# A change to a kernel

A Trainium2 kernel in raw Bass. Each change is traced through the code before it is run; then its result is given, and at the end why.

## The inputs

From the reference program:

~~~python
kernel_name = 'mk_metaformer_d1_conv_nchw128_570e5f'
~~~

The reference program's inputs, by name, type and shape:

~~~text
x: float32 [32, 128, 110, 110]
L0_conv_conv_w: float32 [1, 128, 7, 7]
L0_conv_conv_b: float32 [1]
L0_conv_bn_g: float32 [1]
L0_conv_bn_b: float32 [1]
L0_conv_bn_m: float32 [1]
L0_conv_bn_v: float32 [1]
L0_conv_w_qkv: float32 [384, 128]
L0_conv_b_qkv: float32 [384]
L0_conv_w_o: float32 [128, 128]
L0_conv_b_o: float32 [128]
L0_conv_ln1_g: float32 [128]
L0_conv_ln1_b: float32 [128]
L0_conv_w1: float32 [256, 128]
L0_conv_b1: float32 [256]
L0_conv_w2: float32 [128, 256]
L0_conv_b2: float32 [128]
L0_conv_ln2_g: float32 [128]
L0_conv_ln2_b: float32 [128]
L0_ffn_gate_w: float32 [64, 128]
L0_ffn_gate_b: float32 [64]
L0_ffn_weight1: float32 [64, 129, 512]
L0_ffn_weight2: float32 [64, 513, 128]
~~~

## The kernel

This version passes the check below. Parts that the changes do not touch are left out, as marked.

~~~python
import numpy as np
import concourse.bass as bass
from concourse import mybir
from contextlib import ExitStack
F32 = mybir.dt.float32
BF16 = mybir.dt.bfloat16
U32 = mybir.dt.uint32
ALU = mybir.AluOpType
ACT = mybir.ActivationFunctionType
AX = mybir.AxisListType
C = 128
H = 110
NPIX = H * H
# ... lines 14 to 16 left out
KTOK = 768
NCH = KTOK // 128
HALF = KTOK // 2
# ... lines 20 to 22 left out
E = 64
TOPE = 8
HID = 512
MAPS = NTAP + E
ROWS = NPIX + KTOK
# ... lines 28 to 34 left out
BR = 22
AR = 11
NA = H // AR
YD = 3
LG = 28
DVE_PER, ACT_PER = 800, 20
C_ID, C_ONE, C_LT, C_SH = 0, 128, 256, 384
# ... lines 42 to 47 left out
NCONST = C_RAMP + 7
# ... lines 49 to 72 left out
        self.eng, self.it, self.products = eng, it, {}
    def times(self, per):
        if per not in self.products:
# ... lines 76 to 78 left out
class Own:
    def __init__(self, eng, sem, k, per, before=0):
        self.eng, self.sem, self.per, self.before, self.n = eng, sem, per, before, 0
        self.times = k.times if isinstance(k, Round) else lambda per: k * per
    def step(self, ins):
        ins.then_inc(self.sem, 1)
        self.n += 1
    def wait(self):
        self.eng.wait_ge(self.sem, self.times(self.per) + (self.before + self.n))
    def link(self, ins):
        self.step(ins)
        self.wait()
    def pad(self):
        assert self.n < self.per, self.n
        self.eng.sem_inc(self.sem, self.per - self.n)
# ... lines 94 to 104 left out
def hold(eng, sem):
    eng.sem_inc(sem, 1)
def token_phase(nc, B, io, scr, outer):
    ctx = ExitStack()
    with ctx:
        def sb(name, shape, dt=F32):
            return ctx.enter_context(nc.sbuf_tensor(name, shape, dt))
        sem = outer["sem"]
        K = outer["K"]
        lists = outer["lists"]
# ... lines 115 to 117 left out
        table = scr["table"]
        logits = scr["logits"]
# ... lines 120 to 152 left out
        pix, stok, qtok, sd, rs, bh = [sb(n, [128, 6]) for n in ("pix", "stok", "qtok", "sd", "rs", "bh")]
        pixi = sb("pixi", [128, 6], U32)
        mv = sb("mv", [128, 6, 2])
        bs = sb("bs", [128, 6, 6])
# ... lines 157 to 165 left out
        OE = [sb(f"OE{i}", [128, HALF]) for i in range(2)]
# ... lines 167 to 176 left out
        XG, XP = [pmem[:, 768 * i:768 * (i + 1)].rearrange("p (c n) -> p c n", c=NCH) for i in (0, 1)]
# ... lines 178 to 201 left out
        S = {n: sem(n) for n in names}
        def at(k, per, n):
            return k[0].times(per) + (k[1] * per + n)
# ... lines 205 to 223 left out
        EQ_AT, SEL_AT = 38, 44
        YACT_AT = range(10, 34)
        block = ctx.enter_context(nc.Block())
# ... lines 227 to 241 left out
            def load(k, t):
                n = LAST_GROUP[t - 2] if t >= 2 else LAST_GROUP[t + NX - 2] - GROUPS
                sp.wait_ge(S["rows_ready"], at(k, GROUPS, GROUPS + n))
                m, row = CHUNK_ROWS[t], sum(CHUNK_ROWS[:t])
                sp.dma_start(XR[t % 2][:, 0:m * H],
                             io["x"][bass.ds(number(k), 1), :, row * H:(row + m) * H].rearrange("a c n -> (a c) n")
                             ).then_inc(x_in[t % 2], 16)
            def one(kd, ka, nxt):
                if kd is not None:
                    for t in range(2, NX):
                        load(kd, t)
                    for b in range(5):
                        if b < YD:
                            sp.wait_ge(S["y_rows"], at(kd, YD, b + 1))
                        else:
                            sp.wait_ge(S["y_rows_act"], at(kd, 5 - YD, b - YD + 1))
                        sp.dma_start(table[bass.ds(kd[0].times(ROWS) + b * BR * H, BR * H), :].rearrange("(h w) c -> w h c", w=H),
                                     XT[:, b * BR:(b + 1) * BR, :]).then_inc(S["y_stored"], 16)
                        sp.dma_start(scr["current"][b * BR * H:(b + 1) * BR * H, :].rearrange("(h w) c -> w h c", w=H),
                                     XT[:, b * BR:(b + 1) * BR, :]).then_inc(S["y_stored"], 16)
                if nxt is not None:
                    load(nxt, 0)
                    load(nxt, 1)
                if ka is not None:
                    sp.wait_ge(S["x1_ready"], at(ka, 1, 1))
                    sp.dma_start(table[bass.ds(ka[0].times(ROWS) + (NPIX - ROWS), KTOK), :].rearrange("(t p) c -> p t c", p=128),
                                 X1[:, :, :]).then_inc(S["tok_stored"], 16)
                    sp.wait_ge(S["sel_lg_ready"], at(ka, 1, 1))
                    sp.dma_start(logits[bass.ds(number(ka), 1), :, NPIX:ROWS].rearrange("a e n -> (a e) n"), LS
                                 ).then_inc(S["sel_lg_stored"], 16)
# ... lines 272 to 286 left out
        def _(pool):
            def one(it, kd, ka):
# ... lines 289 to 307 left out
                if kd is not None:
# ... lines 309 to 315 left out
                    for b in range(5):
                        rows = slice(b * BR, (b + 1) * BR)
# ... lines 318 to 336 left out
        def _(act):
            a_ = nc.scalar
# ... lines 339 to 341 left out
            def one(it, kd, ka):
                own = Own(act, act_own, it, ACT_PER)
# ... lines 344 to 350 left out
                def turned(ps, n):
# ... lines 352 to 356 left out
                def gate_logits(first, last):
                    for q in range(first, last):
# ... lines 359 to 366 left out
                        if q % 2:
                            rows = 8 if b < 13 else 6
# ... lines 369 to 381 left out
                if ka is not None:
                    turned(PS[0], 1)
                    act.wait_ge(S["qkv_ps"], at(ka, 3, 1))
                    a_.activation(F[0].rearrange("p (a n) -> p a n", a=2), halves(PS[1]), ACT.Identity, bias=bna[:, 3:4],
                                  scale=0.25).then_inc(S["qk_copied"], 1)
# ... lines 387 to 395 left out
                for n in range(48):
                    if kd is not None and n == GELU_AT:
                        act.wait_ge(S["conv_ready"], at(kd, 1, 1))
                        own.link(a_.activation(t0[:, :], PO[0][0:H, 0:H], ACT.Gelu, bias=bna[0:H, 2:3], scale=bna[0:H, 1:2]))
                        a_.activation(imp[:, :], t0[:, :], ACT.Exp, scale=-1.0).then_inc(S["gelu_exp_ready"], 1)
                    if kd is not None and n == SD2_AT:
                        act.wait_ge(S["var2_ready"], at(kd, 1, 1))
                        a_.activation(t0[:, :], gsc[:, :], ACT.Sqrt, bias=eps[0:H, 1:2]).then_inc(S["sd2_ready"], 1)
                    if kd is not None and n in YACT_AT:
                        first = YD * BR + (n - YACT_AT[0]) * (H - YD * BR) // len(YACT_AT)
                        last = YD * BR + (n + 1 - YACT_AT[0]) * (H - YD * BR) // len(YACT_AT)
# ... lines 407 to 412 left out
                    a_.activation(PR[n % 4][:, :, :], halves(PS[n % 2]), ACT.Exp).then_inc(S["exp_done"], 1)
# ... lines 414 to 433 left out
                if ka is not None:
# ... lines 435 to 437 left out
                    a_.activation(LS.rearrange("p (a n) -> p a n", a=2), halves(PS[0])[0:E], ACT.Identity,
                                  bias=bcol[0:E, 4:5]).then_inc(S["sel_lg_ready"], 1)
                own.pad()
            def heads_out(act, ka, g):
# ... lines 442 to 444 left out
                a_.activation(OE[g % 2][:, :], PD[g % 2][:, 0:HALF], ACT.Copy).then_inc(S["o_copied"], 1)
# ... lines 446 to 449 left out
        def _(dve):
# ... lines 451 to 460 left out
            dve.sem_inc(pool_ready, 1)
# ... lines 462 to 472 left out
            dve.sem_inc(S["setup_done"], 1)
            def one(it, kd, ka):
                own = Own(dve, dve_own, it, DVE_PER, before=DVE_PER)
# ... lines 476 to 481 left out
                def stats(src):
                    for c in range(NCH):
                        step(v.bn_stats(bs[:, c, :], src[:, c, :]))
                    own.wait()
# ... lines 486 to 492 left out
                def tokens():
# ... lines 494 to 496 left out
                    dve.wait_ge(S["tokens_in"], at(ka, 192, 192))
# ... lines 498 to 501 left out
                    own.wait()
# ... lines 503 to 510 left out
                    dve.sem_inc(S["qk_split"], 1)
# ... lines 512 to 526 left out
                def variance():
                    own.wait()
# ... lines 529 to 535 left out
                    v.tensor_tensor(var[:, :], var[:, :], t0[:, :], ALU.add).then_inc(S["var_ready"], 1)
                def scale_maps():
                    dve.wait_ge(S["sd_ready"], at(kd, 1, 1))
# ... lines 539 to 560 left out
                def search(i):
# ... lines 562 to 568 left out
                    v.tensor_reduce(cnt[:, 0:m], cmpb[:, 0:m, :], AX.X, ALU.add).then_inc(S["cnt_ready"], 1)
# ... lines 570 to 574 left out
                def masks():
                    step(v.tensor_scalar(eqx[:, 0:H], imp[:, :], thr[:, 0:1], None, ALU.is_equal))
                    link(v.tensor_scalar(gt[:, :], imp[:, :], thr[:, 0:1], None, ALU.is_gt))
                    v.tensor_reduce(eqx[:, H:H + 1], gt[:, :], AX.X, ALU.add).then_inc(S["eq_ready"], 1)
# ... lines 579 to 587 left out
                def list_operands():
# ... lines 589 to 607 left out
                    own.wait()
                    dve.sem_inc(S["ranks_ready"], 1)
# ... lines 610 to 616 left out
                def read_list():
# ... lines 618 to 625 left out
                    v.tensor_copy(lists[:, bass.ds(kd[0].times(6), 6)], pix[:, :]).then_inc(S["rows_known"], 1)
                def norm_stats(n):
                    stats(U)
                    dve.sem_inc(S["u_var"], 1)
                def norm(gi, n):
# ... lines 631 to 634 left out
                    own.wait()
# ... lines 636 to 650 left out
                for n in range(48):
                    if A:
                        dve.wait_ge(S["max_ps"], at(ka, 48, n + 1))
                        v.tensor_reduce(mx[:, n:n + 1], halves(PS[n % 2]), AX.XY, ALU.max).then_inc(S["max_read"], 1)
# ... lines 655 to 660 left out
                if A:
# ... lines 662 to 666 left out
                    v.tensor_tensor(m3[:, 2, :], mr[:, :], m3[:, 1, :], ALU.subtract).then_inc(S["max_split"], 1)
# ... lines 668 to 703 left out
                if A:
# ... lines 705 to 710 left out
                    dve.sem_inc(S["tokens_ready"], 1)
# ... lines 712 to 715 left out
        def _(pe):
            t = nc.tensor
            pe.sem_inc(S["rows_ready"], GROUPS)
            pe.wait_ge(wloaded, NLOADS * 16)
            t.matmul(PO[0][:, 0:MAPS], K[:, C_ONE:C_ONE + 128], WG[:, :], start=True, stop=True).then_inc(wsummed, 1)
            pe.wait_ge(S["setup_done"], 1)
            def one(it, kd, ka):
# ... lines 723 to 787 left out
                def weigh(m):
                    g, kc = m // 6, m % 6
                    pe.wait_ge(S["exp_done"], at(ka, 48, 2 * m + 2))
# ... lines 791 to 844 left out
                for n in range(48):
# ... lines 846 to 855 left out
                    if n >= 2:
                        pe.wait_ge(S["exp_done"], at(ka, 48, n - 1))
# ... lines 858 to 884 left out
                if A:
                    pe.wait_ge(S["h_ready"], at(ka, 2, 2))
                    for c in range(NCH):
# ... lines 888 to 900 left out
                    project(PS[0], WG[:, NTAP:MAPS], S["sel_lg_ps"])
                if D:
                    pe.wait_ge(S["rows_known"], at(kd, 1, 1))
                if A:
                    pe.wait_ge(S["sel_lg_ready"], at(ka, 1, 1))
            rounds(pe, one)
def pick_phase(nc, B, io, scr, outer):
    ctx = ExitStack()
# ... lines 909 to 976 stand in the diff
            once = Own(dve, own_sem, 0, PER)
# ... lines 978 to 1028 stand in the diff
        def sb(name, shape, dt=F32):
            return ctx.enter_context(nc.sbuf_tensor(name, shape, dt))
        sem = outer["sem"]
        K, PT = outer["K"], outer["PT"]
        PTv = PT[:, :].rearrange("d (b e) -> d e b", e=E)
        W1S = [sb(f"W1S{i}", [C, 4, HID]) for i in range(2)]
        W1B = [sb(f"W1B{i}", [1, 4, HID]) for i in range(2)]
        W2S = [sb(f"W2S{i}", [128, 4, 4, C]) for i in range(2)]
        W2B = [sb(f"W2B{i}", [1, 4, C]) for i in range(2)]
# ... lines 1038 to 1041 left out
        psH = [outer["psum"][i] for i in range(2)]
        psT = [outer["psum"][2 + i] for i in range(2)]
        psO = [outer["psum2"][i][:, 0, :] for i in range(2)]
        w_in = [sem(f"w_in{i}") for i in range(2)]
        S = {n: sem("ex_" + n) for n in "zeroed picked h_ps h_ready hT_ps hT_ready o_ps o_ready stored0 stored1".split()}
        at = lambda k, per, n: k * per + n
        block = ctx.enter_context(nc.Block())
        NG = E // 4
        @block.sync
        def _(sp):
            sp.sem_inc(S["o_ps"], 2)
            with sp.Fori(0, NG // 2) as i:
                for u in range(2):
                    sp.wait_ge(S["o_ps"], at(i, 2, u + 1))
                    e = i * 8 + 4 * u
                    sp.dma_start(W1S[u][:, :, :], io["weight1"][bass.ds(e, 4), 0:C, :].rearrange("e d n -> d e n")
                                 ).then_inc(w_in[u], 16)
                    sp.dma_start(W1B[u][:, :, :], io["weight1"][bass.ds(e, 4), C:C + 1, :].rearrange("e d n -> d e n")
                                 ).then_inc(w_in[u], 16)
                    for c in range(4):
                        sp.dma_start(W2S[u][:, :, c, :], io["weight2"][bass.ds(e, 4), c * 128:(c + 1) * 128, :].rearrange(
                            "e p n -> p e n")).then_inc(w_in[u], 16)
                    sp.dma_start(W2B[u][:, :, :], io["weight2"][bass.ds(e, 4), HID:HID + 1, :].rearrange("e d n -> d e n")
                                 ).then_inc(w_in[u], 16)
        @block.gpsimd
        def _(pool):
            with pool.Fori(0, NG // 2) as i:
                for u in range(2):
                    pool.wait_ge(S["o_ready"], at(i, 2, u + 1))
                    hold(pool, outer["pool_held"])
                    for j in range(4):
                        pool.dma_start(scr["expert_out"][:, bass.ds(i * 8 + 4 * u + j, 1), :].rearrange("b a c -> b (a c)"),
                                       OS[u][32 * j:32 * j + B, :]).then_inc(S[f"stored{u}"], 16)
            for u in range(2):
                pool.wait_ge(S[f"stored{u}"], NG // 2 * 64)
        @block.vector
        def _(dve):
            v = nc.vector
            for u in range(2):
                v.memset(PTE[u][:, :, :], 0.0).then_inc(S["zeroed"], 1)
            dve.wait_ge(S["zeroed"], 2)
            with dve.Fori(0, NG // 2) as i:
                for u in range(2):
                    dve.wait_ge(S["o_ps"], at(i, 2, u + 1))
                    v.tensor_copy(PTE[u][:, :, 0:B], PTv[:, bass.ds(i * 8 + 4 * u, 4), :]).then_inc(S["picked"], 1)
                for u in range(2):
                    dve.wait_ge(S["hT_ps"], at(i, 2, u + 1))
                    v.tensor_copy(HST[u][:, :, :], psT[u][:, :].rearrange("p (c n) -> p c n", c=4)).then_inc(S["hT_ready"], 1)
                    dve.wait_ge(S["o_ps"], at(i, 2, u + 3))
                    v.tensor_copy(OS[u][:, :], psO[u][:, 0:C]).then_inc(S["o_ready"], 1)
                for u in range(2):
                    dve.wait_ge(S[f"stored{u}"], at(i, 64, 64))
        @block.scalar
        def _(act):
            with act.Fori(0, NG // 2) as i:
                for u in range(2):
                    act.wait_ge(S["h_ps"], at(i, 2, u + 1))
                    nc.scalar.activation(HS[u][:, :], psH[u][:, :], ACT.Gelu).then_inc(S["h_ready"], 1)
        @block.tensor
        def _(pe):
            t = nc.tensor
            ones = K[0:1, C_ONE:C_ONE + 32]
            with pe.Fori(0, NG // 2) as i:
                for u in range(2):
                    pe.wait_ge(w_in[u], at(i, 7 * 16, 7 * 16))
                    pe.wait_ge(S["picked"], at(i, 2, u + 1))
# ... lines 1108 to 1112 left out
                for u in range(2):
                    pe.wait_ge(S["h_ready"], at(i, 2, u + 1))
                    for c in range(4):
                        ins = t.transpose(psT[u][:, c * 128:(c + 1) * 128], HS[u][:, c * 128:(c + 1) * 128],
                                          K[:, C_ID:C_ID + 128])
                    ins.then_inc(S["hT_ps"], 1)
                    pe.wait_ge(S["hT_ready"], at(i, 2, u + 1))
                    for c in range(4):
                        for j in range(4):
                            t.matmul(psO[u][32 * j:32 * j + 32, 0:C], HST[u][:, c, 32 * j:32 * j + 32], W2S[u][:, j, c, :],
                                     start=(c == 0), stop=False)
                    for j in range(4):
# ... lines 1125 to 1131 stand in the diff
            return ctx.enter_context(nc.sbuf_tensor(name, shape, dt))
        sem = outer["sem"]
        K, topv, rows, lists = outer["K"], outer["topv"], outer["rows"], outer["lists"]
        table = scr["table"]
        OE = sb("sOE", [128, C])
        XG = sb("sXG", [128, TOPE, C])
        WK = sb("WK", [128, TOPE, C])
        DG = sb("DG", [128, TOPE, 128])
        IR = sb("IR", [128, TOPE, 128])
        EQ = sb("EQ", [128, TOPE, TOPE, 128])
        EL = sb("EL", [128, TOPE, 128])
        rk, tv, dup = sb("rk", [128, TOPE]), sb("tv", [128, TOPE]), sb("dup", [128, TOPE])
        ri = sb("sri", [128, TOPE], U32)
        T6 = [sb(f"T6{s}", [128, NCH, C]) for s in range(2)]
# ... lines 1146 to 1179 stand in the diff
                    pool.indirect_dma_start(table[:, :], bass.IndirectOffsetOnAxis(ap=li[:, n:n + 1], axis=0),
# ... lines 1181 to 1319 stand in the diff
            "sem": lambda name: ctx.enter_context(nc.semaphore(name)),
            "K": ctx.enter_context(nc.sbuf_tensor("K", [128, NCONST], F32)),
            "lists": ctx.enter_context(nc.sbuf_tensor("lists", [128, B * NCH], U32)),
            "topv": ctx.enter_context(nc.sbuf_tensor("topv", [128, B // 2 * TOPE], F32)),
            "rows": ctx.enter_context(nc.sbuf_tensor("rows", [128, B // 2 * TOPE], F32)),
# ... lines 1325 to 1331 stand in the diff
        nc.disable_value_cache = False
# ... lines 1333 to 1340 stand in the diff
    def g(name):
        return np.asarray(inputs[name])
    x = g("x")
    B = x.shape[0]
    b_qkv, b1 = g("L0_conv_b_qkv"), g("L0_conv_b1")
    arrays = {
        "x": x.reshape(B, C, NPIX), "conv_w": g("L0_conv_conv_w").reshape(C, NTAP), "gateT": g("L0_ffn_gate_w").T,
        "wqkvT": g("L0_conv_w_qkv").T, "woT": g("L0_conv_w_o").T, "w1T": g("L0_conv_w1").T, "w2T": g("L0_conv_w2").T,
        "bq": b_qkv[:C], "bk": b_qkv[C:2 * C], "bv": b_qkv[2 * C:], "b_o": g("L0_conv_b_o"),
# ... lines 1350 to 1357 left out
    io = {n: nc.dram_tensor("in_" + n, a.shape, F32, kind="ExternalInput").ap() for n, a in arrays.items()}
    io["out"] = nc.dram_tensor("out", (B, C, NPIX), F32, kind="ExternalOutput").ap()
    scr = {
        "parts": nc.dram_tensor("parts", (2, C, 3, KTOK), BF16, kind="Internal").ap(),
        "current": nc.dram_tensor("current", (NPIX, C), F32, kind="Internal").ap(),
        "table": nc.dram_tensor("table", (B * ROWS, C), F32, kind="Internal").ap(),
        "logits": nc.dram_tensor("logits", (B, E, ROWS), F32, kind="Internal").ap(),
        "picked": nc.dram_tensor("picked", (B // 2 * 128, TOPE * C), F32, kind="Internal").ap(),
        "expert_out": nc.dram_tensor("expert_out", (B, E, C), F32, kind="Internal").ap(),
    }
    build(nc, B, io, scr)
    r = _run(nc, [{"in_" + n: a for n, a in arrays.items()}], core_ids=[0])
    return r.results[0]["out"].reshape(B, C, H, H)
~~~

## The check

Each version is built for the chip and then run in the instruction-level simulator with its race detector on. The run must end, and the outputs must be finite and agree with the reference within bounds. A version can fail by a data race, a semaphore race, a deadlock, NaN or inf, wrong values, a read of memory that it has not written, or a refusal by the build. The simulator fills memory that was never written with NaN and refuses most reads of bytes that still belong to an earlier tile.

## Change 1, to the kernel above

~~~diff
--- before.py
+++ after.py
@@ -909,68 +909,99 @@
     with ctx:
         def sb(name, shape, dt=F32):
             return ctx.enter_context(nc.sbuf_tensor(name, shape, dt))
+        def two(name, shape, dt=F32):
+            return [sb(f"{name}{u}", shape, dt) for u in range(2)]
         sem = outer["sem"]
         K, topv, rows, PT = outer["K"], outer["topv"], outer["rows"], outer["PT"]
-        L = [sb(f"L{u}", [128, ROWS]) for u in range(2)]
+        L = two("L", [128, ROWS])
         ex = sb("ex", [128, ROWS], BF16)
-        mval, pv8, pbase, eps5 = sb("mval", [128, TOPE]), sb("pv8", [128, TOPE]), sb("pbase", [128, 1]), sb("eps5", [128, 1])
-        nmax, z, rz = sb("nmax", [128, 1]), sb("z", [128, 1]), sb("rz", [128, 1])
+        mval, pv8, XG = two("mval", [128, TOPE]), two("pv8", [128, TOPE]), two("XG", [128, TOPE, C])
+        nmax, z, ri = two("nmax", [128, 1]), two("z", [128, 1]), two("ri", [128, TOPE], U32)
+        pbase, eps5, rz = sb("pbase", [128, 1]), sb("eps5", [128, 1]), sb("rz", [128, 1])
         mi = sb("mi", [128, TOPE], U32)
-        ri = sb("ri", [128, TOPE], U32)
         rf = sb("rf", [128, TOPE])
-        XG = sb("XG", [128, TOPE, C])
         XN = sb("XN", [128, TOPE, C])
         bs = sb("pbs", [128, TOPE, 6])
         bh = sb("pbh", [128, TOPE])
         mv = sb("pmv", [128, TOPE, 2])
-        sd, rs = sb("psd", [128, TOPE]), sb("prs", [128, TOPE])
-        pooled = sb("pooled", [128, C])
-        ps = outer["psum"][0]
+        sd, rs, shift = sb("psd", [128, TOPE]), sb("prs", [128, TOPE]), sb("pshift", [128, TOPE])
+        ps = [outer["psum"][u] for u in range(2)]
         own_sem = sem("pick_own")
-        S = {n: sem("pick_" + n) for n in """l_in max_ready exp_done idx_ready rows_in kept var_ready sd_ready
-            pooled_ready turned pair_done""".split()}
+        l_in = [sem(f"pick_l_in{u}") for u in range(2)]
+        S = {n: sem("pick_" + n) for n in """max_ready exp_done idx_ready rows_in kept var_ready sd_ready
+            scale_ready scaled summed""".split()}
         at = lambda k, per, n: k * per + n
         PER = 60
+        PAIRS = B // 2
         block = ctx.enter_context(nc.Block())
         @block.sync
         def _(sp):
-            sp.sem_inc(S["pair_done"], 2)
-            with sp.Fori(0, B // 4) as j:
-              for u in range(2):
-                i = j * 2 + u
-                sp.wait_ge(S["pair_done"], at(i, 1, 1))
-                sp.dma_start(L[u][:, :],
-                             scr["logits"][bass.ds(i * 2, 2), :, :].rearrange("a e n -> (a e) n")).then_inc(S["l_in"], 16)
-                sp.wait_ge(S["l_in"], at(i, 16, 16))
+            def load(j, u):
+                sp.dma_start(L[u][:, :], scr["logits"][bass.ds((j * 2 + u) * 2, 2), :, :].rearrange("a e n -> (a e) n")
+                             ).then_inc(l_in[u], 16)
+            def keep(i, u):
+                sp.wait_ge(S["rows_in"], at(i, 16 * TOPE, 16 * TOPE))
                 hold(sp, outer["sp_held"])
+                sp.dma_start(scr["picked"][bass.ds(i * 128, 128), :], XG[u][:, :, :].rearrange("p k c -> p (k c)")
+                             ).then_inc(S["kept"], 16)
+            for u in range(2):
+                load(0, u)
+            with sp.Fori(0, PAIRS // 2 - 1) as j:
+                for u in range(2):
+                    i = j * 2 + u
+                    sp.wait_ge(S["idx_ready"], at(i, 1, 1))
+                    sp.wait_ge(S["exp_done"], at(i, 1, 1))
+                    load(j + 1, u)
+                    keep(i, u)
+            for u in range(2):
+                keep(PAIRS - 2 + u, u)
+            sp.wait_ge(S["kept"], 16 * PAIRS)
         @block.gpsimd
         def _(pool):
-            with pool.Fori(0, B // 4) as j:
-              for u in range(2):
-                i = j * 2 + u
+            def gather(i, u, first):
                 pool.wait_ge(S["idx_ready"], at(i, 1, 1))
+                if not first:
+                    pool.wait_ge(S["kept"], at(i, 16, -16))
+                    pool.wait_ge(S["scaled"], at(i, 1, -1))
                 hold(pool, outer["pool_held"])
                 for n in range(TOPE):
-                    pool.indirect_dma_start(XG[:, n, :], None, scr["table"][:, :],
-                                            bass.IndirectOffsetOnAxis(ap=ri[:, n:n + 1], axis=0)
+                    pool.indirect_dma_start(XG[u][:, n, :], None, scr["table"][:, :],
+                                            bass.IndirectOffsetOnAxis(ap=ri[u][:, n:n + 1], axis=0)
                                             ).then_inc(S["rows_in"], 16)
-                pool.wait_ge(S["rows_in"], at(i, 16 * TOPE, 16 * TOPE))
-                hold(pool, outer["pool_held"])
-                pool.dma_start(scr["picked"][bass.ds(i * 128, 128), :], XG[:, :, :].rearrange("p k c -> p (k c)")
-                               ).then_inc(S["kept"], 16)
-            pool.wait_ge(S["kept"], 16 * (B // 2))
+            for u in range(2):
+                gather(u, u, True)
+            with pool.Fori(1, PAIRS // 2) as j:
+                for u in range(2):
+                    gather(j * 2 + u, u, False)
+            pool.wait_ge(S["rows_in"], PAIRS * 16 * TOPE)
         @block.scalar
         def _(act):
-            with act.Fori(0, B // 4) as j:
-              for u in range(2):
-                i = j * 2 + u
+            a_ = nc.scalar
+            def front(i, u, first=False):
                 act.wait_ge(S["max_ready"], at(i, 1, 1))
-                nc.scalar.activation(pv8[:, :], mval[:, :], ACT.Exp, bias=nmax[:, 0:1])
-                nc.scalar.activation(ex[:, :], L[u][:, :], ACT.Exp, bias=nmax[:, 0:1],
-                                     accum_out=z[:, 0:1]).then_inc(S["exp_done"], 1)
+                if not first:
+                    act.wait_ge(S["exp_done"], at(i, 1, 0))
+                a_.activation(pv8[u][:, :], mval[u][:, :], ACT.Exp, bias=nmax[u][:, 0:1])
+                a_.activation(ex[:, :], L[u][:, :], ACT.Exp, bias=nmax[u][:, 0:1],
+                              accum_out=z[u][:, 0:1]).then_inc(S["exp_done"], 1)
+            def back(i, u):
                 act.wait_ge(S["var_ready"], at(i, 1, 1))
-                nc.scalar.activation(sd[:, :], mv[:, :, 1], ACT.Sqrt, bias=eps5[:, 0:1]).then_inc(S["sd_ready"], 1)
-                act.wait_ge(S["exp_done"], at(i, 1, 1))
+                a_.activation(sd[:, :], mv[:, :, 1], ACT.Sqrt, bias=eps5[:, 0:1]).then_inc(S["sd_ready"], 1)
+                act.wait_ge(S["scale_ready"], at(i, 1, 1))
+                for n in range(TOPE):
+                    ins = a_.activation(XN[:, n, :], XG[u][:, n, :], ACT.Identity, bias=shift[:, n:n + 1], scale=rs[:, n:n + 1])
+                ins.then_inc(S["scaled"], 1)
+                act.wait_ge(S["summed"], at(i, 1, 1))
+                a_.activation(PT[:, bass.ds(i * 128, 128)], ps[u][:, 0:128], ACT.Copy)
+            front(0, 0, True)
+            front(1, 1)
+            back(0, 0)
+            with act.Fori(1, PAIRS // 2) as j:
+                for u in range(2):
+                    front(j * 2 + u, u)
+                    back(j * 2 + u - 1, 1 - u)
+            back(PAIRS - 1, 1)
+            act.wait_ge(S["exp_done"], PAIRS)
         @block.vector
         def _(dve):
             v = nc.vector
@@ -978,51 +1009,66 @@
             once.step(v.memset(eps5[:, :], 1e-5))
             once.link(v.tensor_copy(pbase[:, :], K[:, C_S1:C_S1 + 1]))
             once.pad()
-            with dve.Fori(0, B // 4) as j:
-              for u in range(2):
-                i = j * 2 + u
-                own = Own(dve, own_sem, i, PER, before=PER)
+            def maxima(own, j, u, i):
+                dve.wait_ge(l_in[u], at(j, 16, 16))
+                hold(dve, outer["dve_held"])
+                own.link(v.max(mval[u][:, :], L[u][:, :]))
+                v.tensor_scalar(nmax[u][:, :], mval[u][:, 0:1], -1.0, None, ALU.mult).then_inc(S["max_ready"], 1)
+            def places(own, i, u):
                 link, step = own.link, own.step
-                Li = L[u][:, :]
-                dve.wait_ge(S["l_in"], at(i, 16, 16))
-                hold(dve, outer["dve_held"])
-                link(v.max(mval[:, :], Li))
-                v.tensor_scalar(nmax[:, :], mval[:, 0:1], -1.0, None, ALU.mult).then_inc(S["max_ready"], 1)
-                link(v.max_index(mi[:, :], mval[:, :], Li))
+                link(v.max_index(mi[:, :], mval[u][:, :], L[u][:, :]))
                 link(v.tensor_copy(rf[:, :], mi[:, :]))
                 link(v.tensor_scalar(rf[:, :], rf[:, :], pbase[:, 0:1], None, ALU.add))
                 step(v.tensor_scalar(pbase[:, :], pbase[:, :], 2.0 * ROWS, None, ALU.add))
                 step(v.tensor_copy(rows[:, bass.ds(i * TOPE, TOPE)], rf[:, :]))
-                v.tensor_copy(ri[:, :], rf[:, :]).then_inc(S["idx_ready"], 1)
+                v.tensor_copy(ri[u][:, :], rf[:, :]).then_inc(S["idx_ready"], 1)
+            def moments(own, i, u):
+                link, step = own.link, own.step
                 dve.wait_ge(S["exp_done"], at(i, 1, 1))
-                link(v.reciprocal(rz[:, :], z[:, :]))
-                link(v.tensor_scalar(pv8[:, :], pv8[:, :], rz[:, 0:1], None, ALU.mult))
-                step(v.tensor_copy(topv[:, bass.ds(i * TOPE, TOPE)], pv8[:, :]))
+                link(v.reciprocal(rz[:, :], z[u][:, :]))
+                link(v.tensor_scalar(pv8[u][:, :], pv8[u][:, :], rz[:, 0:1], None, ALU.mult))
+                step(v.tensor_copy(topv[:, bass.ds(i * TOPE, TOPE)], pv8[u][:, :]))
                 dve.wait_ge(S["rows_in"], at(i, 16 * TOPE, 16 * TOPE))
                 for n in range(TOPE):
-                    step(v.bn_stats(bs[:, n, :], XG[:, n, :]))
+                    step(v.bn_stats(bs[:, n, :], XG[u][:, n, :]))
                 own.wait()
                 combine(v, own, mv, bs, bh)
                 dve.sem_inc(S["var_ready"], 1)
+            def scales(own, i, u):
+                link = own.link
                 dve.wait_ge(S["sd_ready"], at(i, 1, 1))
                 link(v.reciprocal(rs[:, :], sd[:, :]))
-                link(v.tensor_tensor(rs[:, :], rs[:, :], pv8[:, :], ALU.mult))
-                for n in range(TOPE):
-                    step(v.tensor_scalar(XN[:, n, :], XG[:, n, :], mv[:, n, 0:1], rs[:, n:n + 1], ALU.subtract, ALU.mult))
-                own.wait()
-                v.tensor_reduce(pooled[:, :], XN[:, :, :].rearrange("p k c -> p c k"), AX.X, ALU.add
-                                ).then_inc(S["pooled_ready"], 1)
-                dve.wait_ge(S["turned"], at(i, 1, 1))
-                v.tensor_copy(PT[:, bass.ds(i * 128, 128)], ps[:, 0:128]).then_inc(S["pair_done"], 1)
+                link(v.tensor_tensor(rs[:, :], rs[:, :], pv8[u][:, :], ALU.mult))
+                v.scalar_tensor_tensor(shift[:, :], mv[:, :, 0], -1.0, rs[:, :], ALU.mult, ALU.mult
+                                       ).then_inc(S["scale_ready"], 1)
+                dve.wait_ge(S["scaled"], at(i, 1, 1))
+            def one(j, u, first, last=False):
+                i = j * 2 + u
+                own = Own(dve, own_sem, i, PER, before=PER)
+                if not last:
+                    maxima(own, j, u, i)
+                if not first:
+                    moments(own, i - 1, 1 - u)
+                if not last:
+                    places(own, i, u)
+                if not first:
+                    scales(own, i - 1, 1 - u)
                 own.pad()
-                dve.wait_ge(S["kept"], at(i, 16, 16))
+            one(0, 0, True)
+            one(0, 1, False)
+            with dve.Fori(1, PAIRS // 2) as j:
+                for u in range(2):
+                    one(j, u, False)
+            one(PAIRS // 2, 0, False, True)
         @block.tensor
         def _(pe):
-            with pe.Fori(0, B // 4) as j:
-              for u in range(2):
-                i = j * 2 + u
-                pe.wait_ge(S["pooled_ready"], at(i, 1, 1))
-                nc.tensor.transpose(ps[:, 0:128], pooled[:, :], K[:, C_ID:C_ID + 128]).then_inc(S["turned"], 1)
+            with pe.Fori(0, PAIRS // 2) as j:
+                for u in range(2):
+                    pe.wait_ge(S["scaled"], at(j * 2 + u, 1, 1))
+                    for n in range(TOPE):
+                        ins = nc.tensor.matmul(ps[u][:, 0:128], XN[:, n, :], K[:, C_ID:C_ID + 128],
+                                               start=(n == 0), stop=(n == TOPE - 1))
+                    ins.then_inc(S["summed"], 1)
 def expert_phase(nc, B, io, scr, outer):
     ctx = ExitStack()
     with ctx:
@@ -1125,7 +1171,7 @@
                         ins = t.matmul(psO[u][32 * j:32 * j + 32, 0:C], ones, W2B[u][:, j, :], start=False, stop=True)
                     ins.then_inc(S["o_ps"], 1)
                 pe.wait_ge(S["o_ready"], at(i, 2, 2))
-def scatter_phase(nc, B, io, scr, outer):
+def finish_phase(nc, B, io, scr, outer):
     ctx = ExitStack()
     with ctx:
         def sb(name, shape, dt=F32):
@@ -1146,34 +1192,67 @@
         li = sb("li", [128, 2 * NCH], U32)
         own_sem = sem("sc_own")
         S = {n: sem("sc_" + n) for n in """loaded diag_ready spread_ps eq_ready sums_ps rows_ready scattered
-            tokens_in tokens_out tokens_done""".split()}
+            tokens_in tokens_out tokens_done turned copied0 copied1 copied2""".split()}
         at = lambda k, per, n: k * per + n
         PER = 60
+        PAIRS = B // 2
         psA = outer["psum2"][0]
         psB = outer["psum2"][1]
-        psC = outer["psum"][0]
+        psC = outer["psum"][3]
+        NT, PX = 11, 10
+        TWO = 2 * NT
+        RING = 7
+        FT = [sb(f"FT{i}", [H, PX, C]) for i in range(RING)]
+        OT = [sb(f"OT{i}", [C, H, PX]) for i in range(RING)]
+        PARTS = [(0, 4), (4, 4), (8, 2)]
+        NP = len(PARTS)
+        ps = [outer["psum"][i] for i in range(NP)]
+        f_in = [sem(f"f_in{i}") for i in range(RING)]
+        f_out = [sem(f"f_out{i}") for i in range(RING)]
+        USES = [len(range(i, TWO, RING)) for i in range(RING)]
+        EQ_AT, EL_AT, SUM_AT, ADD_AT = 1, 5, 6, 11
         block = ctx.enter_context(nc.Block())
+        def move(fn, n, part):
+            a, m = PARTS[part]
+            return fn(OT[n % RING][:, :, a:a + m].rearrange("c p a -> c a p"),
+                      ps[part][:, 0:m * H].rearrange("c (a p) -> c a p", a=m))
         @block.sync
         def _(sp):
-            with sp.Fori(0, B // 2) as i:
-                sp.dma_start(OE[:, :], scr["expert_out"][bass.ds(i * 2, 2), :, :].rearrange("a e c -> (a e) c")
+            def picked(k):
+                sp.dma_start(OE[:, :], scr["expert_out"][bass.ds(k * 2, 2), :, :].rearrange("a e c -> (a e) c")
                              ).then_inc(S["loaded"], 16)
-                sp.dma_start(XG[:, :, :].rearrange("p k c -> p (k c)"), scr["picked"][bass.ds(i * 128, 128), :]
+                sp.dma_start(XG[:, :, :].rearrange("p k c -> p (k c)"), scr["picked"][bass.ds(k * 128, 128), :]
                              ).then_inc(S["loaded"], 16)
-                sp.wait_ge(S["scattered"], at(i, 16 * TOPE, 16 * TOPE))
-                for s in range(2):
-                    sp.dma_start(T6[s][:, :, :], table[bass.ds(i * 2 * ROWS + s * ROWS + NPIX, KTOK), :].rearrange(
-                        "(t p) c -> p t c", p=128)).then_inc(S["tokens_in"], 16)
+            def one(k, more):
+                sp.wait_ge(S["scattered"], at(k, 16 * TOPE, 16 * TOPE))
+                sp.wait_ge(S["tokens_out"], at(k, 2 * NCH * 16, 2 * NCH * 16))
+                if more:
+                    picked(k + 1)
+                for n in range(TWO):
+                    s, tile = n // NT, n % NT
+                    before = n - RING if n >= RING else RING * (USES[n] - 1) + n - TWO
+                    sp.wait_ge(S["turned"], at(k, NP * TWO, NP * (TWO + before + 1)))
+                    sp.dma_start(FT[n % RING][:, :, :], table[bass.ds(k * 2 * ROWS + s * ROWS + tile * H * PX, H * PX), :
+                                                              ].rearrange("(p a) c -> p a c", a=PX)).then_inc(f_in[n % RING], 16)
+            picked(0)
+            with sp.Fori(0, PAIRS - 1) as k:
+                one(k, True)
+            one(PAIRS - 1, False)
         @block.gpsimd
         def _(pool):
             pool.sem_inc(S["tokens_done"], 1)
-            with pool.Fori(0, B // 2) as i:
+            with pool.Fori(0, PAIRS) as i:
                 pool.wait_ge(S["rows_ready"], at(i, 1, 1))
                 hold(pool, outer["pool_held"])
                 for n in range(TOPE):
                     pool.indirect_dma_start(table[:, :], bass.IndirectOffsetOnAxis(ap=ri[:, n:n + 1], axis=0),
                                             XG[:, n, :], None, bounds_check=B * ROWS - 1, oob_is_err=False
                                             ).then_inc(S["scattered"], 16)
+                pool.wait_ge(S["scattered"], at(i, 16 * TOPE, 16 * TOPE))
+                hold(pool, outer["pool_held"])
+                for s in range(2):
+                    pool.dma_start(T6[s][:, :, :], table[bass.ds(i * 2 * ROWS + s * ROWS + NPIX, KTOK), :].rearrange(
+                        "(t p) c -> p t c", p=128)).then_inc(S["tokens_in"], 16)
                 pool.wait_ge(S["tokens_in"], at(i, 32, 32))
                 hold(pool, outer["pool_held"])
                 for n in range(2 * NCH):
@@ -1181,139 +1260,134 @@
                                             T6[n // NCH][:, n % NCH, :], None).then_inc(S["tokens_out"], 16)
                 pool.wait_ge(S["tokens_out"], at(i, 2 * NCH * 16, 2 * NCH * 16))
                 pool.sem_inc(S["tokens_done"], 1)
-            pool.wait_ge(S["scattered"], B // 2 * 16 * TOPE)
-            pool.wait_ge(S["tokens_out"], B // 2 * 2 * NCH * 16)
+        @block.scalar
+        def _(act):
+            for r in range(RING):
+                act.sem_inc(f_out[r], 16)
+            for part in (0, 2):
+                act.sem_inc(S[f"copied{part}"], 1)
+            def store(k, n):
+                s, tile = n // NT, n % NT
+                for part in range(NP):
+                    act.wait_ge(S[f"copied{part}"], at(k, TWO, n + 2))
+                hold(act, outer["act_held"])
+                act.dma_start(io["out"][bass.ds(k * 2 + s, 1), :, tile * H * PX:(tile + 1) * H * PX].rearrange(
+                    "b c n -> (b c) n"), OT[n % RING][:, :, :].rearrange("c p a -> c (p a)")).then_inc(f_out[n % RING], 16)
+            with act.Fori(0, PAIRS) as k:
+                for n in range(TWO):
+                    act.wait_ge(f_out[n % RING], at(k, USES[n % RING] * 16, 16 * (n // RING) + 16))
+                    for part in (0, 2):
+                        act.wait_ge(S["turned"], at(k, NP * TWO, NP * (TWO + n) + part + 1))
+                        move(lambda o, i: nc.scalar.activation(o, i, ACT.Copy), n, part).then_inc(S[f"copied{part}"], 1)
+                    if n:
+                        store(k, n - 1)
+                store(k, TWO - 1)
+            for r in range(RING):
+                act.wait_ge(f_out[r], 16 + PAIRS * USES[r] * 16)
         @block.vector
         def _(dve):
             v = nc.vector
-            with dve.Fori(0, B // 2) as i:
-                own = Own(dve, own_sem, i, PER)
+            dve.sem_inc(S["copied1"], 1)
+            def operands(own, k):
                 link, step = own.link, own.step
-                step(v.tensor_copy(rk[:, :], rows[:, bass.ds(i * TOPE, TOPE)]))
-                link(v.tensor_copy(tv[:, :], topv[:, bass.ds(i * TOPE, TOPE)]))
+                step(v.tensor_copy(rk[:, :], rows[:, bass.ds(k * TOPE, TOPE)]))
+                link(v.tensor_copy(tv[:, :], topv[:, bass.ds(k * TOPE, TOPE)]))
                 v.tensor_tensor(DG[:, :, :], bc(K[:, C_ID:C_ID + 128], [128, TOPE, 128], 1), bc(rk[:, :], [128, TOPE, 128], 2),
                                 ALU.mult).then_inc(S["diag_ready"], 1)
-                dve.wait_ge(S["loaded"], at(i, 32, 32))
+                dve.wait_ge(S["loaded"], at(k, 32, 32))
                 for n in range(TOPE):
                     step(v.tensor_scalar(WK[:, n, :], OE[:, :], tv[:, n:n + 1], None, ALU.mult))
-                dve.wait_ge(S["spread_ps"], at(i, 1, 1))
-                link(v.tensor_copy(IR[:, :, :].rearrange("p (a k) n -> p a (k n)", a=2), psA[:, :, :]))
-                for n in range(TOPE):
-                    step(v.tensor_scalar(EQ[:, n, :, :], IR[:, :, :], rk[:, n:n + 1], None, ALU.is_equal))
+            def spread(own, k):
+                dve.wait_ge(S["spread_ps"], at(k, 1, 1))
+                own.link(v.tensor_copy(IR[:, :, :].rearrange("p (a k) n -> p a (k n)", a=2), psA[:, :, :]))
+            def equal(own, first, last):
+                for n in range(first, last):
+                    own.step(v.tensor_scalar(EQ[:, n, :, :], IR[:, :, :], rk[:, n:n + 1], None, ALU.is_equal))
+            def earlier(own):
                 own.wait()
                 for n in range(TOPE):
-                    step(v.tensor_tensor(EL[:, n, :], EQ[:, n, n, :], K[:, C_LT:C_LT + 128], ALU.mult))
+                    own.step(v.tensor_tensor(EL[:, n, :], EQ[:, n, n, :], K[:, C_LT:C_LT + 128], ALU.mult))
                 own.wait()
                 dve.sem_inc(S["eq_ready"], 1)
-                dve.wait_ge(S["sums_ps"], at(i, 1, 1))
+            def add(own, k):
+                link, step = own.link, own.step
+                dve.wait_ge(S["sums_ps"], at(k, 1, 1))
                 link(v.tensor_tensor(XG[:, :, :].rearrange("p (a k) c -> p a (k c)", a=2),
                                      XG[:, :, :].rearrange("p (a k) c -> p a (k c)", a=2), psB[:, :, :], ALU.add))
                 link(v.tensor_scalar(dup[:, :], psC[:, 0:TOPE], 0.5, FAR, ALU.is_ge, ALU.mult))
                 link(v.tensor_tensor(dup[:, :], dup[:, :], rk[:, :], ALU.add))
-                dve.wait_ge(S["tokens_done"], at(i, 1, 1))
-                step(v.tensor_copy(li[:, :], lists[:, bass.ds(i * 2 * NCH, 2 * NCH)]))
+                dve.wait_ge(S["tokens_done"], at(k, 1, 1))
+                step(v.tensor_copy(li[:, :], lists[:, bass.ds(k * 2 * NCH, 2 * NCH)]))
                 link(v.tensor_copy(ri[:, :], dup[:, :]))
                 dve.sem_inc(S["rows_ready"], 1)
-                own.pad()
+            def one(k, out, nxt):
+                own = Own(dve, own_sem, k, PER, before=PER) if nxt is not None and out else Own(dve, own_sem, 0, PER)
+                for n in range(TWO):
+                    if nxt is not None:
+                        if n == 0:
+                            operands(own, nxt)
+                        if n == EQ_AT:
+                            spread(own, nxt)
+                        if EQ_AT <= n < EQ_AT + 4:
+                            equal(own, 2 * (n - EQ_AT), 2 * (n - EQ_AT) + 2)
+                        if n == EL_AT:
+                            earlier(own)
+                        if n == ADD_AT:
+                            add(own, nxt)
+                    if out:
+                        dve.wait_ge(S["turned"], at(k, NP * TWO, NP * (TWO + n) + 2))
+                        dve.wait_ge(f_out[n % RING], at(k, USES[n % RING] * 16, 16 * (n // RING) + 16))
+                        move(v.tensor_copy, n, 1).then_inc(S["copied1"], 1)
+                if nxt is not None:
+                    own.pad()
+            one(0, False, 0)
+            with dve.Fori(0, PAIRS - 1) as k:
+                one(k, True, k + 1)
+            one(PAIRS - 1, True, None)
         @block.tensor
         def _(pe):
             t = nc.tensor
-            with pe.Fori(0, B // 2) as i:
-                pe.wait_ge(S["diag_ready"], at(i, 1, 1))
+            pe.sem_inc(S["turned"], NP * TWO)
+            def spread(k):
+                pe.wait_ge(S["diag_ready"], at(k, 1, 1))
                 for a in range(2):
                     ins = t.matmul(psA[:, a, :], K[:, C_ONE:C_ONE + 128],
                                    DG[:, 4 * a:4 * a + 4, :].rearrange("p k n -> p (k n)"), start=True, stop=True)
                 ins.then_inc(S["spread_ps"], 1)
-                pe.wait_ge(S["eq_ready"], at(i, 1, 1))
-                for m in range(TOPE):
+            def sums(k, first, last):
+                if first == 0:
+                    pe.wait_ge(S["eq_ready"], at(k, 1, 1))
+                for m in range(first, last):
                     for n in range(TOPE):
                         t.matmul(psB[:, m // 4, (m % 4) * 128:(m % 4) * 128 + 128], EQ[:, n, m, :], WK[:, n, :],
                                  start=(n == 0), stop=(n == TOPE - 1))
+            def repeats(k):
                 for m in range(TOPE):
                     for n in range(m):
                         t.matmul(psC[:, m:m + 1], EQ[:, n, m, :], K[:, C_ONE:C_ONE + 1], start=(n == 0), stop=False)
                     ins = t.matmul(psC[:, m:m + 1], EL[:, m, :], K[:, C_ONE:C_ONE + 1], start=(m == 0), stop=True)
                 ins.then_inc(S["sums_ps"], 1)
-def output_phase(nc, B, io, scr, outer):
-    ctx = ExitStack()
-    with ctx:
-        def sb(name, shape, dt=F32):
-            return ctx.enter_context(nc.sbuf_tensor(name, shape, dt))
-        sem = outer["sem"]
-        K = outer["K"]
-        NT, PX = 11, 10
-        RING = 4
-        FT = [sb(f"FT{i}", [H, PX, C]) for i in range(RING)]
-        OT = [sb(f"OT{i}", [C, H, PX]) for i in range(RING)]
-        parts = [(0, 4), (4, 4), (8, 2)]
-        ps = [[outer["psum2"][i][:, 0, :], outer["psum2"][i][:, 1, :], outer["psum"][i][:, :]] for i in range(2)]
-        f_in = [sem(f"f_in{i}") for i in range(RING)]
-        f_out = [sem(f"f_out{i}") for i in range(RING)]
-        S = {n: sem("out_" + n) for n in "turned act_copied dve_copied".split()}
-        at = lambda k, per, n: k * per + n
-        block = ctx.enter_context(nc.Block())
-        TWO = 2 * NT
-        USES = [len(range(i, TWO, RING)) for i in range(RING)]
-        def table_rows(k, s, tile):
-            return scr["table"][bass.ds(k * 2 * ROWS + s * ROWS + tile * H * PX, H * PX), :].rearrange(
-                "(p a) c -> p a c", a=PX)
-        def copies(eng, k, fn, name, mine):
-            for n in range(TWO):
-                eng.wait_ge(S["turned"], at(k, TWO, TWO + n + 1))
-                if n >= RING:
-                    eng.wait_ge(f_out[n % RING], at(k, USES[n % RING] * 16, 16 * (n // RING)))
-                for part in mine(n):
-                    a, m = parts[part]
-                    ins = fn(OT[n % RING][:, :, a:a + m].rearrange("c p a -> c a p"),
-                             ps[n % 2][part][:, 0:m * H].rearrange("c (a p) -> c a p", a=m))
-                ins.then_inc(S[name], 1)
-            for i in range(RING):
-                eng.wait_ge(f_out[i], at(k, USES[i] * 16, USES[i] * 16))
-        @block.sync
-        def _(sp):
-            with sp.Fori(0, B // 2) as k:
+            def one(k, out, nxt):
                 for n in range(TWO):
-                    s, tile = n // NT, n % NT
-                    before = n - RING if n >= RING else RING * (USES[n] - 1) + n - TWO
-                    sp.wait_ge(S["turned"], at(k, TWO, TWO + before + 1))
-                    sp.dma_start(FT[n % RING][:, :, :], table_rows(k, s, tile)).then_inc(f_in[n % RING], 16)
-        @block.gpsimd
-        def _(pool):
-            with pool.Fori(0, B // 2) as k:
-                for n in range(TWO):
-                    s, tile = n // NT, n % NT
-                    pool.wait_ge(S["act_copied"], at(k, TWO, TWO + n + 1))
-                    pool.wait_ge(S["dve_copied"], at(k, TWO, TWO + n + 1))
-                    hold(pool, outer["pool_held"])
-                    pool.dma_start(io["out"][bass.ds(k * 2 + s, 1), :, tile * H * PX:(tile + 1) * H * PX].rearrange(
-                        "b c n -> (b c) n"), OT[n % RING][:, :, :].rearrange("c p a -> c (p a)")).then_inc(f_out[n % RING], 16)
-            for i in range(RING):
-                pool.wait_ge(f_out[i], B // 2 * USES[i] * 16)
-        @block.scalar
-        def _(act):
-            act.sem_inc(S["act_copied"], TWO)
-            with act.Fori(0, B // 2) as k:
-                copies(act, k, lambda o, i: nc.scalar.activation(o, i, ACT.Copy), "act_copied",
-                       lambda n: (0,) if n % 2 else (0, 2))
-        @block.vector
-        def _(dve):
-            dve.sem_inc(S["dve_copied"], TWO)
-            with dve.Fori(0, B // 2) as k:
-                copies(dve, k, lambda o, i: nc.vector.tensor_copy(o, i), "dve_copied",
-                       lambda n: (1, 2) if n % 2 else (1,))
-        @block.tensor
-        def _(pe):
-            pe.sem_inc(S["turned"], TWO)
-            with pe.Fori(0, B // 2) as k:
-                for n in range(TWO):
-                    pe.wait_ge(f_in[n % RING], at(k, USES[n % RING] * 16, 16 * (n // RING + 1)))
-                    pe.wait_ge(S["act_copied"], at(k, TWO, TWO + n - 1))
-                    pe.wait_ge(S["dve_copied"], at(k, TWO, TWO + n - 1))
-                    for part, (a, m) in enumerate(parts):
-                        for j in range(m):
-                            ins = nc.tensor.transpose(ps[n % 2][part][:, j * H:(j + 1) * H], FT[n % RING][:, a + j, :],
-                                                      K[0:H, C_ID:C_ID + H])
-                    ins.then_inc(S["turned"], 1)
+                    if out:
+                        pe.wait_ge(f_in[n % RING], at(k, USES[n % RING] * 16, 16 * (n // RING + 1)))
+                        for part, (a, m) in enumerate(PARTS):
+                            pe.wait_ge(S[f"copied{part}"], at(k, TWO, n + 1))
+                            for j in range(m):
+                                ins = t.transpose(ps[part][:, j * H:(j + 1) * H], FT[n % RING][:, a + j, :],
+                                                  K[0:H, C_ID:C_ID + H])
+                            ins.then_inc(S["turned"], 1)
+                    if nxt is not None:
+                        if n == 0:
+                            spread(nxt)
+                        if SUM_AT <= n < SUM_AT + 4:
+                            sums(nxt, 2 * (n - SUM_AT), 2 * (n - SUM_AT) + 2)
+                        if n == SUM_AT + 4:
+                            repeats(nxt)
+            one(0, False, 0)
+            with pe.Fori(0, PAIRS - 1) as k:
+                one(k, True, k + 1)
+            one(PAIRS - 1, True, None)
 def build(nc, B, io, scr):
     with ExitStack() as ctx:
         outer = {
@@ -1325,7 +1399,7 @@
             "psum2": [ctx.enter_context(nc.psum_tensor(f"pair{i}", [128, 2, 512], F32)) for i in range(2)],
             "psum": [ctx.enter_context(nc.psum_tensor(f"bank{i}", [128, 512], F32)) for i in range(4)],
         }
-        for name in ("pool_held", "pe_held", "sp_held", "dve_held"):
+        for name in ("pool_held", "pe_held", "sp_held", "dve_held", "act_held"):
             outer[name] = outer["sem"](name)
         nc.disable_value_cache = True
         token_phase(nc, B, io, scr, outer)
@@ -1333,8 +1407,7 @@
         outer["PT"] = ctx.enter_context(nc.sbuf_tensor("PT", [C, B * E], F32))
         pick_phase(nc, B, io, scr, outer)
         expert_phase(nc, B, io, scr, outer)
-        scatter_phase(nc, B, io, scr, outer)
-        output_phase(nc, B, io, scr, outer)
+        finish_phase(nc, B, io, scr, outer)
 def kernel(**inputs):
     import concourse.bacc as _bacc
     from concourse.bass_utils import run_bass_kernel_spmd as _run
~~~

### Trace

1. Diff, in order.
- Pick buffers: mval, pv8, XG, nmax, z, ri become pairs; `shift` is added; ps is banks 0 and 1; `l_in` becomes one semaphore per slot, while `kept` and `rows_in` stay single.
- Pick SP: preloads L, loads two pairs ahead, and now issues the `picked` stores. Pick Pool: gathers only, into XG[u], with waits on `kept` and `scaled`.
- Pick ACT: front/back split, scaling moved here, PT written here. Pick DVE: maxima/moments/places/scales pipelined. Pick PE: eight accumulating matmuls replace a transpose.
- Finish phase: scatter and output merged; RING 7, banks 0-2 for transposes, bank 3 for psC; T6 loads on Pool, stores on ACT; new `turned`, `copied0..2`.
- Build: `act_held` is added, one call replaces two.

2. L reuse. `load(j + 1, u)` follows `idx_ready` >= i+1 (max and max_index read L) and `exp_done` >= i+1 (ACT read L). `maxima` waits `l_in[u]` at 16(j+1). j=0: 16; j=1: 32; each slot has one load in flight. The two preloads use two semaphores, so their partial increments cannot mix.

3. Can `rows_in` be met by the next gather? gather(1) needs `idx_ready` >= 2. DVE's one(0,1) runs `moments(own, 0, 0)`, which waits `rows_in` >= 128, before `places(own, 1, 1)` increments `idx_ready`. For i=5, gather(5) is issued after `rows_in` >= 640, all of gathers 0-4. The threshold for pair i is filled by its own gather only. Closed.

4. DVE/ACT handshake. DVE for i: max_ready i+1, moments(i-1), idx_ready i+1, scales(i-1). ACT: front(i), back(i-1). Trip i=1: ACT front(0), front(1), back(0); DVE has issued max_ready 2 before waiting `exp_done` >= 1, so no cycle. The last call has i=PAIRS and only moments and scales of PAIRS-1. mval[u], nmax[u], z[u], pv8[u] are rewritten two pairs later, after `exp_done` and the linked reads. rf and ri[u] are rewritten after `rows_in` of the preceding pair. mv, rs and shift stay untouched until `scaled`, which DVE waits for at the end of scales.

5. Values and operands. ACT computes rs·x + shift, and shift = -mean·rs, equal to the old subtract and multiply. Matmul `XN[:, n, :]` with the identity gives XN transposed, and eight of them sum into one bank, start on n=0. ACT waits `summed` before rewriting XN. ps[u] is written again only after `scaled` of pair i+2, behind ACT's own read of pair i. Legal operands.

6. XG[u] reuse. Pool before gather(i): `pool.wait_ge(S["kept"], at(i, 16, -16))` and `scaled` >= i-1. The second covers ACT's reads, and DVE's bn_stats came earlier. The first must prove that store i-2, a DMA reading XG[u], has finished. Which DMAs feed `kept` at that moment? SP's keep waits only `rows_in` and then issues the store with `.then_inc(S["kept"], 16)`. Before keep(i-1), SP waits `idx_ready` >= i, `exp_done` >= i, and `rows_in` >= 128i. None mentions `kept`.

7. Numbers for i=2. Pool wants `kept` >= 16. keep(0) was issued after rows_in 128. keep(1) may be issued once rows_in is 256. gather(1) carries no wait on `kept` (first=True). DVE's idx_ready 3 comes after rows_in 256, so Pool can stand at the wait with both stores in flight. Eight increments from keep(0) and eight from keep(1) make 16. Then gather(2) writes XG[0] while keep(0) still reads it.

8. Does queue order on SP close this? The Trainium skill's DMA page says completion is not FIFO per issuing engine, and that two DMAs in flight sharing one semaphore can let a threshold pass before the earlier one has landed. So it does not close. Middle trip i=6: the wait is 80; stores 0-4 are wanted; store 5 follows only rows_in 768; gather(5) waited for 64, i.e. stores 0-3. Stores 4 and 5 are mutually unordered, so the same gap recurs. In time, a 512 KiB store will usually end during the eight gathers between, so the values would probably come out right; the ordering is missing.

9. The last `sp.wait_ge(S["kept"], 16 * PAIRS)` asks for the total and is sound.

10. Finish ring. USES = [4,3,3,3,3,3,3]. turned starts at 66, adds 3 per tile. n=7 waits 66k+69: tile 0 done. n=0: before=-1, the previous pair's tile 21. n=6: before=-2, the previous pair's tile 20. f_in for n=21: 64k+64. f_out starts at 16; n=7 waits one store more. Store(n) waits copied at 22k+n+2, which is the initial 1 plus n+1. Each ring semaphore has one DMA in flight.

11. Finish dependency order. DVE n=0: operands(k+1) wait `loaded`, issued by SP before FT loads. PE does spread after tile 0, sums at 6-9 after `eq_ready` (DVE n=5), repeats at 10; DVE adds at 11. No cycle. Own count is 10+1+8+8+5 = 32, below 60. Banks 0-2, 3 and the two pairs are disjoint. Memory: FT 35,840 and OT 30,800 bytes plus about 60 KiB, far from the limit.

12. Table in DRAM. Scatter(k+1) can start after DVE's n=11 while SP still reads pair k's rows from table. The actual rows are those of pair k+1 (pbase grows by 2·ROWS), so the bytes are disjoint. A checker that charges the indirect write with all of `table[:, :]` would report a data race; the printed lines do not settle that.

13. Weighing. Everything else pairs up. The shared `kept` is a wait that increments of two unordered stores can meet, on every steady trip, in the earlier phase. The table overlap is second and depends on how indirect writes are accounted for. A pass remains possible if same-queue completions are treated as ordered. The forecast is a semaphore race at Pool's `kept` wait.

Verdict before the run: it fails with a semaphore race (chance of passing: 35 in 100).

### Result

The version failed with a semaphore race.

~~~text
SemaphoreRace: Pool (I-8440) waits for semaphore $187 pick_kept >= 16, which can be met by SP (I-8336) (incremented it to 16) and also by SP (I-8360) (incremented it to 32): on hardware the wait may pass after either.
~~~

## Trying a fix

Steps 6 to 8 found this fault. Pool's `pick_kept >= 16` is its wait for i=2; the two SP increments, to 16 and to 32, belong to `keep(0, 0)` and `keep(1, 1)`. The repair counts each XG slot's stores alone, so `kept` becomes two semaphores.

~~~diff
--- before.py
+++ after.py
@@ -929,5 +929,6 @@
         own_sem = sem("pick_own")
         l_in = [sem(f"pick_l_in{u}") for u in range(2)]
-        S = {n: sem("pick_" + n) for n in """max_ready exp_done idx_ready rows_in kept var_ready sd_ready
+        kept = [sem(f"pick_kept{u}") for u in range(2)]
+        S = {n: sem("pick_" + n) for n in """max_ready exp_done idx_ready rows_in var_ready sd_ready
             scale_ready scaled summed""".split()}
         at = lambda k, per, n: k * per + n
@@ -944,5 +945,5 @@
                 hold(sp, outer["sp_held"])
                 sp.dma_start(scr["picked"][bass.ds(i * 128, 128), :], XG[u][:, :, :].rearrange("p k c -> p (k c)")
-                             ).then_inc(S["kept"], 16)
+                             ).then_inc(kept[u], 16)
             for u in range(2):
                 load(0, u)
@@ -956,11 +957,13 @@
             for u in range(2):
                 keep(PAIRS - 2 + u, u)
-            sp.wait_ge(S["kept"], 16 * PAIRS)
+            for u in range(2):
+                sp.wait_ge(kept[u], PAIRS // 2 * 16)
         @block.gpsimd
         def _(pool):
-            def gather(i, u, first):
+            def gather(j, u, first):
+                i = j * 2 + u
                 pool.wait_ge(S["idx_ready"], at(i, 1, 1))
                 if not first:
-                    pool.wait_ge(S["kept"], at(i, 16, -16))
+                    pool.wait_ge(kept[u], at(j, 16, 0))
                     pool.wait_ge(S["scaled"], at(i, 1, -1))
                 hold(pool, outer["pool_held"])
@@ -970,8 +973,8 @@
                                             ).then_inc(S["rows_in"], 16)
             for u in range(2):
-                gather(u, u, True)
+                gather(0, u, True)
             with pool.Fori(1, PAIRS // 2) as j:
                 for u in range(2):
-                    gather(j * 2 + u, u, False)
+                    gather(j, u, False)
             pool.wait_ge(S["rows_in"], PAIRS * 16 * TOPE)
         @block.scalar
~~~

Before gather j of slot u, exactly j stores have been issued on `kept[u]`; the next one needs that gather's `rows_in`, so it is ordered after Pool's wait. One semaphore is added: counting on from $187 gives about 234, below 256. The final waits total 16 per store. The main risk is a hidden fault in the finish phase, where the indirect scatter to `table[:, :]` overlaps the FT loads in time and may be charged with the whole table. Chance of passing: 66 in 100.

The patched version passed the check.

The run confirms that one `kept` semaphore per slot removes the refusal and that no second fault stops the check; the patched version was not run on a chip. It is a cure: each `kept[u]` threshold counts stores of the slot that Pool refills. The pipelining and the overlap of stores from different slots stay, at the price of one more semaphore. The passing check also shows that the `table` overlap which the forecast feared raises no objection there.

## Why change 1 failed

The rule that decides the case is on the Trainium skill's DMA page: completion is not FIFO per issuing engine, so two DMAs in flight on one semaphore can meet a threshold before the earlier one has landed. Here increments of store 1 from engines that are ahead can make up the 16 while some of store 0's are still missing, as in step 7's eight and eight.

Before the change, DVE ended each pair with `dve.wait_ge(S["kept"], at(i, 16, 16))`, so a later pair's store could not be in flight with it.

A chip could be harmed: gather 2 could overwrite `XG[0]` while store 0 still reads it, and wrong rows would reach `picked` (not run).

The trace in hindsight. The forecast was right. Steps 6 to 8 decided it, and their numbers for the middle trip hold: pair 6 waits for 80, with stores 4 and 5 unordered. Step 8's remark that the values "would probably come out right" is a timing guess (not run). Step 12 left open whether the indirect scatter is charged with all of `table`. The patched version leaves the finish phase as it was and passed, so this checker raises no objection there.

To carry over. When one buffer becomes two and the wait between their DMAs moves or disappears, list every DMA that can be in flight on each shared semaphore at each wait. If one of them is not counted by the wait, and is ordered neither after the wait nor after the increments that the wait counts, the threshold does not say which of them has landed, even when one engine issued both. A wait for the total of all of them is sound.
